# A change to a kernel

A Trainium2 kernel in raw Bass. Each change is traced through the code before it is run; then its result is given, and at the end why.

## The inputs

From the reference program:

~~~python
kernel_name = 'mk_recurrent_d2_jaxref_r8_6c4351'
~~~

The reference program's inputs, by name, type and shape:

~~~text
L0_attn_x: float32 [16, 512, 128]
L0_attn_x_proj_w: float32 [64, 128]
L0_attn_dt_proj_w: float32 [128, 32]
L0_attn_dt_proj_b: float32 [128]
L0_attn_A_log: float32 [128, 16]
L0_attn_D: float32 [128]
L0_attn_x_proj_b_w: float32 [64, 128]
L0_attn_dt_proj_b_w: float32 [128, 32]
L0_attn_dt_proj_b_b: float32 [128]
L0_attn_A_b_log: float32 [128, 16]
L0_attn_D_b: float32 [128]
L0_ffn_router_w: float32 [128, 8]
L0_ffn_w1: float32 [128, 512]
L0_ffn_b1: float32 [512]
L0_ffn_w2: float32 [512, 128]
L0_ffn_b2: float32 [128]
L1_attn_W_in: float32 [384, 128]
L1_attn_W_zxbcdt: float32 [772, 128]
L1_attn_conv_w: float32 [512, 4]
L1_attn_conv_b: float32 [512]
L1_attn_dt_bias: float32 [4]
L1_attn_A_log: float32 [4]
L1_attn_D_param: float32 [4]
L1_attn_norm_pre_w: float32 [128]
L1_attn_norm_gated_w: float32 [256]
L1_attn_W_out: float32 [128, 256]
L1_ffn_wqkv: float32 [2, 128, 1536]
L1_ffn_q_scale: float32 [2, 64]
L1_ffn_k_scale: float32 [2, 64]
L1_ffn_wo: float32 [2, 512, 128]
L1_ffn_ln_g: float32 [2, 128]
L1_ffn_ln_b: float32 [2, 128]
L1_ffn_w1: float32 [2, 128, 682]
L1_ffn_b1: float32 [2, 682]
L1_ffn_w2: float32 [2, 341, 128]
L1_ffn_b2: float32 [2, 128]
~~~

## The kernel

This version passes the check below. Parts that the changes do not touch are left out, as marked.

~~~python
from contextlib import ExitStack
import numpy as np
import concourse.bass as bass
from concourse import mybir
F32 = mybir.dt.float32
BF16 = mybir.dt.bfloat16
I32 = mybir.dt.int32
ALU = mybir.AluOpType
ACT = mybir.ActivationFunctionType
AX = mybir.AxisListType
NB, T, D = 16, 512, 128
P = 128
NT = T // P
# ... lines 14 to 16 left out
HM, PM, DI = 4, 64, 256
TAPS = 4
HA, DH, INNER = 8, 64, 512
# ... lines 20 to 34 left out
TABLES = ("cosq", "sinq", "cosk", "sink")
# ... lines 36 to 43 left out
A_JOBS = ([("xT", "a_xT", 1), ("mean", "a_xn", 1), ("var", "a_ln", 1), ("dlow", "a_dlow", 1),
           ("bc0", "a_bcr", 1), ("bc1", "a_bcr", 2), ("z0", "a_zrel", 1), ("z1", "a_zrel", 2), ("router", "a_rd", 1)]
          + [(f"up{m}", "a_h1", m + 1) for m in range(4)] + [("rbc", "a_rbc", 1)]
# ... lines 47 to 56 stand in the diff
UNITS = [(half, g) for half in range(2) for g in range(HA // 2)]
NU = len(UNITS)
UNIT = 4
LAG_T, LAG_V = 2, 3
UNITS_END = UNIT + NU + LAG_V
for _l in range(NL):
    for _s in range(UNITS_END):
        _n = _s - UNIT
        if _s < NT:
            B_JOBS += [(f"q{_l}{_s}", "t_sin", 8 * _l + 2 * _s + 1), (f"k{_l}{_s}", "t_sin", 8 * _l + 2 * _s + 2)]
            B_JOBS += [(f"v{_l}{_w}", "t_v", 7 * _l + _w) for _w in (2 * _s + 1, 2 * _s + 2) if _w < NW]
        if 2 <= _s < 2 + NT:
            B_JOBS += [(f"qt{_l}{_s - 2}", "t_q", 8 * _l + 2 * _s - 2), (f"kt{_l}{_s - 2}", "t_k", 4 * _l + _s - 1)]
        if 0 <= _n < NU:
            B_JOBS += [(f"S{_l}_{_n}", "t_sub", NU * _l + _n + 1)]
        if LAG_T <= _n < NU + LAG_T:
            B_JOBS += [(f"PT{_l}_{_n - LAG_T}", "t_PT", NU * _l + _n - LAG_T + 1)]
    B_JOBS += [(f"wo{_l}", "f_xa", _l + 1), (f"lmean{_l}", "f_xr", _l + 1), (f"lvar{_l}", "f_ln", _l + 1)]
# ... lines 75 to 93 stand in the diff
            return a0 + (slot - b0) * (a1 - a0) // (b1 - b0)
PER = dict(load=16, store=16, a_mid=2, a_bch=2, a_bcr=2, a_zabs=2, a_zrel=2, a_top=4, a_h1=4, a_down=4,
           a_dA=2 * NS, a_Cs=2 * NS, a_bx=2 * NS, a_h=2 * NS, a_hc=2 * NS, a_yacc=2 * NS,
           m_xs=4, m_sz=2, m_ea=3, m_ld=4, m_L=4, m_M=4, m_Ce=3, m_xdt=2, m_sttmp=2, m_st=3, m_y2=2, m_y3=2,
           m_ysq=2, t_xs=2 * NL, f_xs=2 * NL, t_v=7 * NL, t_k=4 * NL, t_r=4 * NL, t_rln=4 * NL, t_clip=4 * NL, t_oT=4 * NL,
# ... lines 99 to 104 left out
def build(nc, x, wpack, cpack, mask, tables, taps, rowpack, out):
    ctx = ExitStack()
    with ctx:
# ... lines 108 to 110 left out
        def sem(name):
            if name not in sems:
                sems[name] = ctx.enter_context(nc.semaphore(name))
            return sems[name]
        def step(name, i, k=None):
            per = PER.get(name, 1)
            return sem(name), i * per + (per if k is None else k)
        def later(i):
            return not isinstance(i, int) or i > 0
        def before(name, i, k=None):
            per = PER.get(name, 1)
            return sem(name), i * per + ((per if k is None else k) - per)
        banks = [ctx.enter_context(nc.psum_tensor(f"bank{b}", [P, 512], F32)) for b in range(8)]
        y_acc, o_acc = banks[2], banks[7]
# ... lines 125 to 130 left out
        def bank(ring, job):
            return place(ring, job)[0]
# ... lines 133 to 138 left out
        def used(ring, job, i):
            return later(i) or not reader(ring, job)[1]
        def vacant(ring, job, i):
            (_, name, k), earlier = reader(ring, job)
            return before(name, i, k) if earlier else step(name, i, k)
        def full(ring, job):
            return sem(f"{ring}bank{place(ring, job)[1]}_full")
        def filled(ring, job, i):
            _, b, k, per = place(ring, job)
            return sem(f"{ring}bank{b}_full"), i * per + k + 1
# ... lines 149 to 153 left out
        def c(name, a=0, b=None, rows=slice(0, P)):
            at, n = COFF[name]
            return C[rows, at + a:at + (n if b is None else b)]
        ident = c("ident")
# ... lines 158 to 168 left out
        wz_f, wdt_f = w("mwz"), w("mwdt")
        wout_f = w("wout").rearrange("p (g n) -> p g n", g=2)
        wc_f = sb("wc_f", [TAPS, 512])
# ... lines 172 to 192 left out
        xn2 = sb("xn2", [T])
        rsB = sb("rsB", [T])
        xs0 = sb("xs0", [T + 1])
        hpad = sb("hpad", [T + 3])
# ... lines 197 to 218 left out
        vt = sb("vt", [NW - 1, INNER])
        Pm = sb("Pm", [3, T])
# ... lines 221 to 225 left out
        sq = Pm
        xsA, x2, xo = xs0, x1b, xa
        gl, ha = on, kT
        big1 = kT[:, :, :].rearrange("p q (h l) -> p q h l", h=HM)
        big2 = oT[:, :, :].rearrange("p q (h l) -> p q h l", h=HM)
        xbc, sz, y3 = vt[:, 0:4], vt[:, 4:6], PT
# ... lines 232 to 238 stand in the diff
        dtb_row = rows_b[:, 0:16]
        alog_row = rows_b[:, 16:32]
        def over(ap, n):
            return ap.unsqueeze(2).to_broadcast([ap.shape[0], ap.shape[1], n])
        def each(ap, n):
            return ap.unsqueeze(1).to_broadcast([ap.shape[0], n, ap.shape[1]])
        def wait_alone(e, name, i, k=None):
            per = PER.get(name, 1)
            value = i * per + (per if k is None else k)
            if not isinstance(i, int):
                value = e.snap(value)
# ... lines 250 to 253 left out
        def share(stage):
            at = [next(stage)]
            def upto(slot):
                while at[0] <= slot:
                    at[0] = next(stage, DONE)
# ... lines 259 to 264 stand in the diff
        def alone(stage):
            share(stage)(DONE - 1)
# ... lines 267 to 279 stand in the diff
            sp.dma_start(W[:, :], wpack).then_inc(sem("weights"), 16)
            sp.dma_start(C[:, :], cpack).then_inc(sem("consts"), 16)
            sp.dma_start(Pm[:, :, :].rearrange("p a b -> p (a b)")[:, 0:640], mask).then_inc(sem("mask"), 16)
            for l in range(NL):
                sp.dma_start(rot[:, l], tables).then_inc(sem("tables"), 16)
            sp.dma_start(tmp1[:, 0, :], rowpack[32:32 + T].partition_broadcast(P)).then_inc(sem("scales"), 16)
            sp.dma_start(wc_f[:, :, :], taps.partition_broadcast(P)).then_inc(sem("taps"), 16)
            sp.dma_start(rows_b[:, :], rowpack[0:32].partition_broadcast(P)).then_inc(sem("rows"), 16)
            def prologue(i):
                yield PRO
                if later(i):
                    sp.wait_ge(*before("a_xT", i))
                src = x_v[i] if isinstance(i, int) else x_v[bass.ds(i, 1)].rearrange("b p q d -> (b p) q d")
                sp.dma_start(x_tok[:, :, :], src).then_inc(sem("load"), 16)
            def scan(i):
# ... lines 295 to 306 stand in the diff
            mm = nc.tensor.matmul
            pe.wait_ge(sem("setup"), SETUP)
            def prologue(i):
                yield PRO
                pe.wait_ge(*step("load", i))
                if used("A", "xT", i):
                    pe.wait_ge(*vacant("A", "xT", i))
                b = bank("A", "xT")
                for q in range(NT):
                    last = nc.tensor.transpose(b[:, q * P:(q + 1) * P], x_tok[:, q, :], ident)
                last.then_inc(full("A", "xT"), 1)
                yield PRO + 1
                pe.wait_ge(*step("a_xT", i))
                if used("A", "mean", i):
                    pe.wait_ge(*vacant("A", "mean", i))
                b = bank("A", "mean")
                mm(b[:, :], centre[:, :], xT[:, :], start=True, stop=True).then_inc(full("A", "mean"), 1)
                yield PRO + 2
                pe.wait_ge(*step("a_xsq", i))
                if used("A", "var", i):
                    pe.wait_ge(*vacant("A", "var", i))
                b = bank("A", "var")
                mm(b[:, :], inv128[:, :], xsq[:, :], start=True, stop=True).then_inc(full("A", "var"), 1)
                yield PRO + 3
                pe.wait_ge(*step("a_xn", i))
                if used("A", "dlow", i):
                    pe.wait_ge(*vacant("A", "dlow", i))
                b = bank("A", "dlow")
                mm(b[0:64, :], w("wdelta"), xn[:, :], start=True, stop=True).then_inc(full("A", "dlow"), 1)
                for d in range(2):
                    if used("A", f"bc{d}", i):
                        pe.wait_ge(*vacant("A", f"bc{d}", i))
                    b = bank("A", f"bc{d}")
                    mm(b[0:96, :], w("wbc", 96 * d, 96 * d + 96), xn[:, :],
                       start=True, stop=True).then_inc(full("A", f"bc{d}"), 1)
                yield PRO + 4
                pe.wait_ge(*step("a_dlow", i))
                for d in range(2):
                    r = slice(RK * d, RK * d + RK)
                    if used("A", f"z{d}", i):
                        pe.wait_ge(*vacant("A", f"z{d}", i))
                    b = bank("A", f"z{d}")
                    mm(b[:, :], w("dtw", rows=r), dlow[r, :], start=True, stop=True).then_inc(full("A", f"z{d}"), 1)
                if used("A", "router", i):
                    pe.wait_ge(*vacant("A", "router", i))
# ... lines 352 to 354 left out
                last.then_inc(full("A", "router"), 1)
# ... lines 356 to 383 left out
            def scan(i):
                def accumulate(k):
                    pe.wait_ge(*step("a_hc", i, k + 1))
                    if k == 0:
                        pe.wait_ge(*step("a_fo", i))
                    mm(y_acc[:, :], ident, hc[:, k % 2, :], start=(k == 0), stop=(k == 2 * NS - 1))\
                        .then_inc(sem("a_yacc"), 1)
                yield SCAN
                pe.wait_ge(*step("a_parts", i))
                for k in range(2 * NS):
                    yield SCAN + k
                    d, s = k // NS, k % NS
                    for name, o in (("B", 0), ("C", NS)):
                        if used("A", f"{name}{k}", i):
                            pe.wait_ge(*vacant("A", f"{name}{k}", i))
                        b = bank("A", f"{name}{k}")
                        mm(b[:, :], sel16[0:96, o + s:o + s + 1].to_broadcast([96, P]), parts[0:96, d, :], start=True, stop=True)\
                            .then_inc(full("A", f"{name}{k}"), 1)
                    if k >= 2:
                        accumulate(k - 2)
                yield A_END
                accumulate(2 * NS - 2)
                accumulate(2 * NS - 1)
            def norm_sum(ring, job, i, weights, rhs):
                if used(ring, job, i):
                    pe.wait_ge(*vacant(ring, job, i))
                b = bank(ring, job)
                mm(b[:, :], weights, rhs, start=True, stop=True).then_inc(full(ring, job), 1)
            def head(i):
# ... lines 413 to 419 left out
                pe.wait_ge(*step("m_xn", i))
# ... lines 421 to 426 left out
                pe.wait_ge(*step("m_h", i))
                if used("A", "mdt", i):
                    pe.wait_ge(*vacant("A", "mdt", i))
# ... lines 430 to 433 left out
                last.then_inc(full("A", "mdt"), 1)
                yield HEAD + 6
                pe.wait_ge(*step("m_dta", i))
                if used("A", "acs", i):
                    pe.wait_ge(*vacant("A", "acs", i))
                b = bank("A", "acs")
                mm(b[:, 0:16], c("tri"), dta[:, :], start=True, stop=True).then_inc(full("A", "acs"), 1)
                yield HEAD + 7
                pe.wait_ge(*step("m_acs", i))
                if used("A", "acl", i):
# ... lines 444 to 464 stand in the diff
                        pe.wait_ge(*vacant("B", f"ab{q}", i))
                    b = bank("B", f"ab{q}")
                    for h in range(HM):
                        n = q * HM + h
# ... lines 469 to 475 stand in the diff
                b = bank("B", "G")
                for q in range(NT):
                    ts = slice(q * P, (q + 1) * P)
                    last = mm(b[:, ts], xbc[:, 2, ts], xbc[:, 3, ts], start=True, stop=True)
# ... lines 480 to 493 stand in the diff
                    if used("B", f"st{q}", i):
                        pe.wait_ge(*vacant("B", f"st{q}", i))
# ... lines 496 to 502 stand in the diff
                for g in range(2):
                    if used("B", f"y{g}", i):
                        pe.wait_ge(*vacant("B", f"y{g}", i))
                    b = bank("B", f"y{g}")
                    for q in range(NT):
                        for hh in range(2):
                            h = 2 * g + hh
                            dst = b[hh * PM:(hh + 1) * PM, q * P:(q + 1) * P]
                            last = mm(dst, xdt[:, q, h, :], big2[:, q, h, :], start=True, stop=(q == 0))
# ... lines 512 to 518 stand in the diff
                for g in range(2):
                    pe.wait_ge(*step("m_ysq", i, g + 1))
                    last = mm(b[:, :], inv256[:, :], tmp2[:, g, :], start=(g == 0), stop=(g == 1))
                last.then_inc(full("B", "yss"), 1)
                if used("B", "mo", i):
                    pe.wait_ge(*vacant("B", "mo", i))
                b = bank("B", "mo")
                for g in range(2):
                    last = mm(b[:, :], wout_f[:, g, :], y3[:, g, :], start=(g == 0), stop=(g == 1))
                last.then_inc(full("B", "mo"), 1)
                for l in range(NL):
# ... lines 530 to 532 left out
                    pe.wait_ge(*step("t_xs", i, 2 * l + 2))
# ... lines 534 to 539 left out
                    def channel_major(s):
                        for kind, name in enumerate(("qt", "kt")):
                            pe.wait_ge(*step("t_qk", i, 8 * l + 2 * s + kind + 1))
                            if used("B", f"{name}{l}{s}", i):
                                pe.wait_ge(*vacant("B", f"{name}{l}{s}", i))
# ... lines 545 to 548 left out
                            last.then_inc(full("B", f"{name}{l}{s}"), 1)
                    def scores(n):
# ... lines 551 to 554 left out
                        if used("B", f"S{l}_{n}", i):
                            pe.wait_ge(*vacant("B", f"S{l}_{n}", i))
# ... lines 557 to 564 left out
                        last.then_inc(full("B", f"S{l}_{n}"), 1)
                    def turn(n):
                        pe.wait_ge(*step("t_P", i, NU * l + n + 1))
                        if used("B", f"PT{l}_{n}", i):
                            pe.wait_ge(*vacant("B", f"PT{l}_{n}", i))
                        b = bank("B", f"PT{l}_{n}")
                        for wi in range(4):
                            last = nc.tensor.transpose(b[:, wi * P:(wi + 1) * P], Pm[:, n % 3, wi * P:(wi + 1) * P], ident)
                        last.then_inc(full("B", f"PT{l}_{n}"), 1)
                    def weigh(n):
# ... lines 575 to 577 left out
                            pe.wait_ge(*step("t_v", i, 7 * l + (3 if half == 0 else 7)))
                        if n % 2 == 0:
# ... lines 580 to 586 stand in the diff
                                h = 2 * g + hh
                                to = (n % 2) * 256 + wi * WIN
                                last = mm(o_acc[hh * DH:(hh + 1) * DH, to:to + WIN],
# ... lines 590 to 592 left out
                    for s in range(UNITS_END):
# ... lines 594 to 606 left out
                    pe.wait_ge(*step("t_oT", i, 4 * l + 4))
                    if used("B", f"wo{l}", i):
                        pe.wait_ge(*vacant("B", f"wo{l}", i))
# ... lines 610 to 612 left out
                    last.then_inc(full("B", f"wo{l}"), 1)
# ... lines 614 to 621 left out
                    for m, (at, n) in enumerate(HT):
                        for kind, o in (("fg", HID), ("fa", 0)):
                            if used("B", f"{kind}{l}{m}", i):
                                pe.wait_ge(*vacant("B", f"{kind}{l}{m}", i))
                            b = bank("B", f"{kind}{l}{m}")
                            mm(b[0:n, :], w(f"w1_{l}", o + at, o + at + n), tmp1[:, 1, :], start=True, stop=True)\
                                .then_inc(full("B", f"{kind}{l}{m}"), 1)
                    yield at_l + UNITS_END + 4
                    if used("B", f"fd{l}", i):
                        pe.wait_ge(*vacant("B", f"fd{l}", i))
                    b = bank("B", f"fd{l}")
                    for m, (at, n) in enumerate(HT):
                        pe.wait_ge(*step("f_ha", i, 3 * l + m + 1))
# ... lines 635 to 649 stand in the diff
            act.wait_ge(sem("weights"), 16)
            act.wait_ge(sem("rows"), 16)
            def tables():
                nc.scalar.preload_act_table_set("natural_log_exp_and_others")
            def shifted(dst, src, name, after, i, k):
                act.wait_ge(*step(after, i, k))
                nc.scalar.copy(dst[0:64, 0:T], src[0:64, :]).then_inc(sem(name), 1)
                nc.scalar.copy(dst[64:P, 1:T + 1], src[64:P, :]).then_inc(sem(name), 1)
            tables()
            f(neg_a[:, :], w("alog"), ACT.Exp).then_inc(sem("expA"), 1)
            f(neg_am[:, :], alog_row, ACT.Exp).then_inc(sem("expA"), 1)
            act.wait_ge(sem("setup"), SETUP)
            def prologue(i):
# ... lines 663 to 665 left out
                if later(i):
                    act.wait_ge(*before("a_x1", i))
                nc.scalar.copy(xT[:, :], b[:, :]).then_inc(sem("a_xT"), 1)
# ... lines 669 to 671 left out
                if later(i):
                    act.wait_ge(*before("m_h", i))
# ... lines 674 to 679 left out
                f(rstd[:, :], xsq[:, :], ACT.Exp, scale=-0.5).then_inc(sem("a_rstd"), 1)
# ... lines 681 to 683 left out
                nc.scalar.copy(dlow[0:64, :], b[0:64, :]).then_inc(sem("a_dlow"), 1)
                for d in range(2):
                    act.wait_ge(*filled("A", f"bc{d}", i))
                    b = bank("A", f"bc{d}")
                    nc.scalar.copy(parts[0:96, d, :], b[0:96, :]).then_inc(sem("a_bch"), 1)
# ... lines 689 to 696 left out
                f(ez[:, :, :], ez[:, :, :], ACT.Exp, scale=-1.0).then_inc(sem("a_ez"), 1)
# ... lines 698 to 700 left out
                f(rt[:, 1], rt[:, 0], ACT.Exp).then_inc(sem("a_re"), 1)
# ... lines 702 to 712 left out
                nc.scalar.copy(rbc[:, :], b[:, :]).then_inc(sem("a_rbc"), 1)
# ... lines 714 to 717 left out
            def scan(i):
                yield SCAN
                act.wait_ge(*step("a_delta", i))
                for k in range(2 * NS):
                    yield SCAN + k
                    if k >= 2:
                        act.wait_ge(*step("a_h", i, k - 1))
                    f(dA[:, k % 2, :], delta[:, k // NS, :], ACT.Exp, scale=neg_a[:, k:k + 1])\
                        .then_inc(sem("a_dA"), 1)
                    act.wait_ge(*filled("A", f"C{k}", i))
                    b = bank("A", f"C{k}")
                    if k >= 2:
                        act.wait_ge(*step("a_hc", i, k - 1))
                    nc.scalar.copy(Cs[:, k % 2, :], b[:, :]).then_inc(sem("a_Cs"), 1)
            def head(i):
                yield HEAD
                act.wait_ge(*filled("A", "hmean", i))
                b = bank("A", "hmean")
                f(xsq[:, :], b[:, :], ACT.Square).then_inc(sem("m_xsq"), 1)
                yield HEAD + 1
                act.wait_ge(*filled("A", "hvar", i))
                b = bank("A", "hvar")
                f(xsq[:, :], b[:, :], ACT.Ln, bias=col_eps[:, 0:1]).then_inc(sem("m_ln"), 1)
                act.wait_ge(*step("m_ln", i))
                f(xsq[:, :], xsq[:, :], ACT.Exp, scale=-0.5).then_inc(sem("m_r"), 1)
                yield HEAD + 2
                act.wait_ge(*step("m_q", i))
                f(xc[:, :], mq[:, :], ACT.Square).then_inc(sem("m_qsq"), 1)
                yield HEAD + 3
                act.wait_ge(*filled("A", "mss", i))
                b = bank("A", "mss")
                f(xsq[:, :], b[:, :], ACT.Ln, bias=col_eps[:, 0:1]).then_inc(sem("m_qln"), 1)
                act.wait_ge(*step("m_qln", i))
                f(xsq[:, :], xsq[:, :], ACT.Exp, scale=-0.5).then_inc(sem("m_qr"), 1)
                yield HEAD + 5
                act.wait_ge(*step("m_dtz", i))
                f(dtk[:, 1], dtk[:, 0], ACT.Abs).then_inc(sem("m_dabs"), 1)
                act.wait_ge(*step("m_dabs", i))
                f(dtk[:, 2], dtk[:, 1], ACT.Exp, scale=-1.0).then_inc(sem("m_dez"), 1)
                act.wait_ge(*step("m_dez", i))
                f(dtk[:, 3], dtk[:, 2], ACT.Ln, bias=col_one[:, 0:1]).then_inc(sem("m_dln"), 1)
                yield HEAD + 7
                act.wait_ge(*filled("A", "acl", i))
                b = bank("A", "acl")
# ... lines 762 to 775 stand in the diff
                for t in range(2):
                    act.wait_ge(*filled("B", f"mz{t}", i))
# ... lines 778 to 800 stand in the diff
                act.wait_ge(*step("m_yln", i))
                f(rsB[:, :], rsB[:, :], ACT.Exp, scale=-0.5).then_inc(sem("m_yr"), 1)
                for l in range(NL):
                    at_l = LAYER + l * LAYER_SLOTS
                    for s in range(UNITS_END):
                        yield at_l + s
                        n = s - UNIT
                        if s < NT:
# ... lines 809 to 814 left out
                            for at in (2 * s + 1, 2 * s + 2):
                                if at < NW:
                                    act.wait_ge(*filled("B", f"v{l}{at}", i))
                                    b = bank("B", f"v{l}{at}")
                                    nc.scalar.copy(vt[:, at - 1, :], b[:, :]).then_inc(sem("t_v"), 1)
# ... lines 820 to 822 left out
                            f(rqk[:, s], rqk[:, s], ACT.Exp, scale=-0.5).then_inc(sem("t_r"), 1)
# ... lines 824 to 835 left out
                        if LAG_T <= n < NU + LAG_T:
# ... lines 837 to 841 left out
                            nc.scalar.copy(PT[:, k % 2, :], b[:, :]).then_inc(sem("t_PT"), 1)
                        if 0 <= n < NU:
                            act.wait_ge(*step("t_sub", i, NU * l + n + 1))
                            f(Pm[:, n % 3, :], Pm[:, n % 3, :], ACT.Exp).then_inc(sem("t_exp"), 1)
                        if LAG_V <= n < NU + LAG_V and (n - LAG_V) % 2 == 1:
# ... lines 847 to 849 left out
                            nc.scalar.copy(oT[:, g - 1:g + 1, half * 256:(half + 1) * 256],
                                           o_acc[:, :].rearrange("p (g t) -> p g t", g=2)).then_inc(sem("t_oT"), 1)
# ... lines 852 to 862 left out
                    f(rsB[:, :], rsB[:, :], ACT.Exp, scale=-0.5).then_inc(sem("f_r"), 1)
# ... lines 864 to 871 left out
                    tables()
                    yield at_l + UNITS_END + 4
                    if l + 1 < NL:
                        shifted(xs0, yB, "t_xs", "f_y", i, l + 1)
# ... lines 876 to 889 stand in the diff
            steps = [0]
            def done(ins):
# ... lines 892 to 904 left out
            dve.wait_ge(sem("tables"), 16 * NL)
# ... lines 906 to 927 left out
            def prologue(i):
# ... lines 929 to 991 left out
            def scan(i):
                yield SCAN
                dve.wait_ge(*step("a_u", i))
                for k in range(2 * NS):
                    yield SCAN + k
                    d = k // NS
                    dve.wait_ge(*filled("A", f"B{k}", i))
                    b = bank("A", f"B{k}")
                    v.tensor_tensor(bx[:, k % 2, :], u[:, d, :], b[:, :], ALU.mult).then_inc(sem("a_bx"), 1)
                    dve.wait_ge(*step("a_bx", i, k + 1))
                    dve.wait_ge(*step("a_dA", i, k + 1))
                    if k >= 2:
                        dve.wait_ge(*step("a_hc", i, k - 1))
                    o, a, b = hst[:, k % 2, :], dA[:, k % 2, :], bx[:, k % 2, :]
                    if d:
                        o, a, b = o[:, ::-1], a[:, ::-1], b[:, ::-1]
                    v.tensor_tensor_scan(o, a, b, 0.0, ALU.mult, ALU.add).then_inc(sem("a_h"), 1)
                yield A_END
                dve.wait_ge(*step("a_yacc", i))
                v.scalar_tensor_tensor(out=ys[:, :], in0=xn[:, :], scalar=dsum[:, 0:1], in1=y_acc[:, :],
                                       op0=ALU.mult, op1=ALU.add).then_inc(sem("a_y"), 1)
                dve.wait_ge(*step("a_y", i))
                dve.wait_ge(*step("a_gate", i))
                v.tensor_tensor(ys[:, :], ys[:, :], gate[:, :], ALU.mult).then_inc(sem("a_yg"), 1)
                dve.wait_ge(*step("a_yg", i))
                if later(i):
                    dve.wait_ge(*before("m_x1b", i))
                v.tensor_tensor(x1[:, :], xT[:, :], ys[:, :], ALU.add).then_inc(sem("a_x1"), 1)
            def head(i):
# ... lines 1021 to 1023 left out
                v.tensor_tensor(xn2[:, :], b[:, :], xsq[:, :], ALU.mult).then_inc(sem("m_xn"), 1)
# ... lines 1025 to 1033 left out
                v.tensor_tensor(hpad[:, 3:3 + T], mq[:, :], xsq[:, :], ALU.mult).then_inc(sem("m_h"), 1)
# ... lines 1035 to 1058 left out
                yield HEAD + 6
# ... lines 1060 to 1062 left out
                yield HEAD + 7
                dve.wait_ge(*filled("A", "acl", i))
                b = bank("A", "acl")
# ... lines 1066 to 1074 stand in the diff
                        n = q * HM + h
# ... lines 1076 to 1087 stand in the diff
                    dts = dt[:, :].rearrange("p (q h) -> p q h", q=NT)[:, :, 2 * g:2 * g + 2]
                    v.tensor_tensor(xdt[:, :, 2 * g:2 * g + 2, :],
                                    b[:, :].rearrange("p (q h d) -> p q h d", q=NT, h=2),
                                    dts.unsqueeze(3).to_broadcast([P, NT, 2, PM]), ALU.mult)\
                        .then_inc(sem("m_xdt"), 1)
# ... lines 1093 to 1100 stand in the diff
                    add = b[:, 0:256].rearrange("p (h d) -> p h d", h=HM)
                    if q == 0:
                        v.tensor_copy(st[:, 0], add).then_inc(sem("m_st"), 1)
                    else:
                        dve.wait_ge(*step("m_st", i, q))
                        v.tensor_tensor(sttmp[:, :, :], st[:, q - 1], over(etot[:, q * HM:(q + 1) * HM], PM), ALU.mult)\
# ... lines 1107 to 1119 stand in the diff
                v.tensor_tensor(tmp1[:, 0, :], b[:, :], rsB[:, :], ALU.mult).then_inc(sem("m_sm1"), 1)
                for l in range(NL):
                    xin = xn2 if l == 0 else yB
                    at_l = LAYER + l * LAYER_SLOTS
# ... lines 1124 to 1126 left out
                    for s in range(UNITS_END):
                        yield at_l + s
                        n = s - UNIT
                        if s < NT:
                            for kind, name in enumerate(("q", "k")):
# ... lines 1132 to 1138 left out
                                v.tensor_tensor(tmp1[:, kind, :].rearrange("p (h d) -> p h d", h=HA), heads,
                                                each(rot[:, l, 2 * kind, s, :], HA), ALU.mult).then_inc(sem("t_cos"), 1)
# ... lines 1141 to 1173 left out
                    if l == 0:
                        if later(i):
                            dve.wait_ge(*before("store", i))
# ... lines 1177 to 1193 left out
                    yield at_l + UNITS_END + 4
# ... lines 1195 to 1198 left out
                yield B_END
                dve.wait_ge(*step("g2", i))
# ... lines 1201 to 1207 stand in the diff
            pool.wait_ge(sem("setup"), SETUP)
            prior = []
            def prologue(i):
                yield PRO + 4
                pool.wait_ge(*step("a_mid", i))
                if prior:
                    pool.wait_ge(*prior[-1])
                g_.tensor_tensor(parts[64:96, :, :], bcr[64:96, :, :], parts[64:96, :, :], ALU.subtract)\
                    .then_inc(sem("a_parts"), 1)
                prior.append(step("a_parts", i))
            def scan(i):
                prior.clear()
                for k in range(2 * NS):
                    yield SCAN + k
                    pool.wait_ge(*step("a_h", i, k + 1))
                    pool.wait_ge(*step("a_Cs", i, k + 1))
                    if k >= 2:
                        pool.wait_ge(*step("a_yacc", i, k - 1))
                    if prior:
                        pool.wait_ge(*prior[-1])
                    g_.tensor_tensor(hc[:, k % 2, :], hst[:, k % 2, :], Cs[:, k % 2, :], ALU.mult)\
                        .then_inc(sem("a_hc"), 1)
                    prior.append(step("a_hc", i, k + 1))
            def head(i):
                prior.clear()
                yield HEAD + 2
                pool.wait_ge(*step("m_t1", i))
                pool.wait_ge(*step("m_t2", i))
                if prior:
# ... lines 1237 to 1245 stand in the diff
                        pool.wait_ge(*prior[-1])
# ... lines 1247 to 1253 stand in the diff
                    pool.wait_ge(*prior[-1])
                g_.tensor_tensor(xdd[:, :, :, :].rearrange("p q h d -> p (q h) d"),
# ... lines 1256 to 1262 stand in the diff
                    if prior:
# ... lines 1264 to 1270 stand in the diff
                g_.tensor_tensor(sm[:, :], tmp1[:, 0, :], mq[:, :], ALU.add).then_inc(sem("m_sm"), 1)
                prior.append(step("m_sm", i))
                for l in range(NL):
                    for s in range(UNITS_END):
                        yield LAYER + l * LAYER_SLOTS + s
# ... lines 1276 to 1295 left out
                        if 1 <= n < NU + 1:
                            k = n - 1
                            pool.wait_ge(*step("t_rinv", i, NU * l + k + 1))
                            pool.wait_ge(*prior[-1])
# ... lines 1300 to 1306 stand in the diff
    def put(name, a):
# ... lines 1308 to 1310 left out
    put("ident", np.eye(P, dtype=np.float32))
    put("tri", (r[:, None] <= r[None, :]).astype(np.float32))
    last = np.zeros((P, P), np.float32)
# ... lines 1314 to 1333 left out
    tables = np.zeros((P, len(TABLES), NT, DH), np.float32)
# ... lines 1335 to 1394 left out
def kernel(**inputs):
# ... lines 1396 to 1399 left out
    cp, mask, tables = shape_constants()
# ... lines 1401 to 1407 left out
~~~

## The check

Each version is built for the chip and then run in the instruction-level simulator with its race detector on. The run must end, and the outputs must be finite and agree with the reference within bounds. A version can fail by a data race, a semaphore race, a deadlock, NaN or inf, wrong values, a read of memory that it has not written, or a refusal by the build. The simulator fills memory that was never written with NaN and refuses most reads of bytes that still belong to an earlier tile. The race detector takes semaphore waits and drains, with what follows from them, as order. Queue order serves between TensorE's matmuls and transposes, except in the row-tile case below; on another engine it does not order a compute instruction's write after an earlier compute instruction's read, whatever the distance. It also counts as data races, when nothing orders them, two engines on one PSUM bank and 32-partition quadrant, reads included; two matmuls from different row tiles of one tiling mode into one bank and quadrant; and two Pool instructions in which different Q7 cores both read or both write the same 16 partitions, the cores being counted from each operand's start partition. A wait on an engine's compute instruction covers its earlier compute instructions. Most reads of SBUF or PSUM bytes last written under another tensor's name are refused, padding included.

## Change 1, to the kernel above

~~~diff
--- before.py
+++ after.py
@@ -47,10 +47,9 @@
           + [job for k in range(2 * NS) for job in ((f"B{k}", "a_bx", k + 1), (f"C{k}", "a_Cs", k + 1))]
           + [("hmean", "m_xn", 1), ("hvar", "m_ln", 1), ("mq", "m_t1", 1), ("mqr", "m_t2", 1), ("mss", "m_qln", 1),
              ("mdt", "m_dtz", 1), ("acs", "m_acs", 1), ("acl", "m_dlast", 1)])
-B_JOBS = ([(f"cx{t}", "m_xs", t + 1) for t in range(4)] + [(f"mz{t}", "m_sz", t + 1) for t in range(2)]
-          + [("ab0", "m_ld", 1)]
-          + [(f"ab{q}", "m_ea", q) for q in range(1, NT)]
-          + [("G", "m_G", 1), ("bt", "m_bt", 1), ("xt0", "m_xdt", 1), ("xt1", "m_xdt", 2)]
+B_JOBS = ([("ab0", "m_ld", 1)] + [(f"ab{q}", "m_ea", q) for q in range(1, NT)]
+          + [(f"cx{t}", "m_xs", t + 1) for t in range(4)] + [(f"mz{t}", "m_sz", t + 1) for t in range(2)]
+          + [("G", "m_M", 4), ("bt", "m_bt", 1), ("xt0", "m_xdt", 1), ("xt1", "m_xdt", 2)]
           + [(f"st{q}", "m_st", q + 1) for q in range(NT - 1)]
           + [("y0", "m_y2", 1), ("y1", "m_y2", 2), ("yss", "m_yln", 1), ("mo", "m_sm1", 1)])
 NW = T // WIN
@@ -75,19 +74,18 @@
     for _m in range(3):
         B_JOBS += [(f"fg{_l}{_m}", "f_gl", 3 * _l + _m + 1), (f"fa{_l}{_m}", "f_ha", 3 * _l + _m + 1)]
     B_JOBS += [(f"fd{_l}", "f_y", _l + 1)]
-B_JOBS += [("xo", "xo", 1)]
 SCAN = 0
 A_END = SCAN + 2 * NS
 HEAD = A_END + 1
 PRO = HEAD + 8
 A_SLOTS = PRO + 9
-LAYER = 10
+LAYER = 11
 LAYER_SLOTS = UNITS_END + 5
 B_END = LAYER + NL * LAYER_SLOTS
 B_SLOTS = B_END + 2
 DONE = A_SLOTS + B_SLOTS
-PACE = [(0, 0), (LAYER, 15), (LAYER + UNITS_END, 26), (LAYER + LAYER_SLOTS, HEAD), (LAYER + LAYER_SLOTS + 8, PRO),
-        (B_END - 1, A_SLOTS), (B_SLOTS, A_SLOTS)]
+PACE = [(0, 2), (LAYER, 16), (LAYER + UNITS_END, 28), (LAYER + LAYER_SLOTS, HEAD), (LAYER + LAYER_SLOTS + 5, PRO),
+        (LAYER + LAYER_SLOTS + UNITS_END, A_SLOTS - 1), (B_END, A_SLOTS - 1), (B_SLOTS, A_SLOTS)]
 def pace(slot):
     for (b0, a0), (b1, a1) in zip(PACE, PACE[1:]):
         if b0 <= slot <= b1:
@@ -232,7 +230,6 @@
         xdt = xdt_b[:, :, :].rearrange("p a (b h d) -> p (a b) h d", b=2, h=HM)
         xdd = xdd_b[:, :, :].rearrange("p a (b h d) -> p (a b) h d", b=2, h=HM)
         btok = Pm[:, 0, :].rearrange("p (q n) -> p q n", q=NT)
-        Gm = Pm[:, 1, :].rearrange("p (q n) -> p q n", q=NT)
         onf = on[:, :, :].rearrange("p a b -> p (a b)")
         st = onf[:, 0:768].rearrange("p (q h d) -> p q h d", q=3, h=HM)
         sttmp = onf[:, 768:1024].rearrange("p (h d) -> p h d", h=HM)
@@ -259,6 +256,7 @@
             return upto
         def both(stage_a, stage_b):
             a, b = share(stage_a), share(stage_b)
+            a(pace(0) - 1)
             for slot in range(B_SLOTS):
                 b(slot)
                 a(pace(slot + 1) - 1)
@@ -267,13 +265,14 @@
         def chain(*stages):
             for stage in stages:
                 yield from stage
-        def run(e, prologue, scan, head, stage_b):
+        def run(e, prologue, scan, head, stage_b, finish):
             alone(chain(prologue(0), scan(0), head(0), prologue(1)))
-            both(chain(scan(1), head(1), prologue(2)), stage_b(0))
+            both(chain(scan(1), head(1), prologue(2)), stage_b(0, None))
             with e.Fori(2, NB - 1) as i:
-                both(chain(scan(i), head(i), prologue(e.snap(i + 1))), stage_b(e.snap(i - 1)))
-            both(chain(scan(NB - 1), head(NB - 1)), stage_b(NB - 2))
-            alone(stage_b(NB - 1))
+                both(chain(scan(i), head(i), prologue(e.snap(i + 1))), stage_b(e.snap(i - 1), e.snap(i - 2)))
+            both(chain(scan(NB - 1), head(NB - 1)), stage_b(NB - 2, NB - 3))
+            alone(stage_b(NB - 1, NB - 2))
+            finish(NB - 1)
         block = ctx.enter_context(nc.Block())
         @block.sync
         def _(sp):
@@ -295,12 +294,15 @@
                 yield A_END
             def head(i):
                 yield HEAD
-            def stage_b(i):
-                yield B_END + 1
+            def stage_b(i, ended):
+                yield 2
+                if ended is not None:
+                    finish(ended)
+            def finish(i):
                 sp.wait_ge(*step("xo", i))
                 dst = out_v[i] if isinstance(i, int) else out_v[bass.ds(i, 1)].rearrange("b p q d -> (b p) q d")
                 sp.dma_start(dst, xo[:, :].rearrange("p (q d) -> p q d", q=NT)).then_inc(sem("store"), 16)
-            run(sp, prologue, scan, head, stage_b)
+            run(sp, prologue, scan, head, stage_b, finish)
             sp.wait_ge(sem("store"), NB * 16)
         @block.tensor
         def _(pe):
@@ -444,21 +446,9 @@
                     pe.wait_ge(*vacant("A", "acl", i))
                 b = bank("A", "acl")
                 mm(b[:, 0:16], c("lastrow"), acs[:, :], start=True, stop=True).then_inc(full("A", "acl"), 1)
-            def stage_b(i):
-                pe.wait_ge(*step("m_h", i))
-                for t in range(4):
-                    yield t // 2
-                    if used("B", f"cx{t}", i):
-                        pe.wait_ge(*vacant("B", f"cx{t}", i))
-                    b = bank("B", f"cx{t}")
-                    for k in range(TAPS):
-                        last = mm(b[:, :], wc_f[:, k, t * P:(t + 1) * P], hpad[:, k:k + T],
-                                  start=(k == 0), stop=(k == TAPS - 1))
-                    last.then_inc(full("B", f"cx{t}"), 1)
-                for t in range(2):
-                    norm_sum("B", f"mz{t}", i, wz_f[:, t * P:(t + 1) * P], hpad[:, 3:3 + T])
+            def stage_b(i, ended):
                 for q in range(NT):
-                    yield 3 + q // 2
+                    yield q // 2
                     if q == 0:
                         pe.wait_ge(*step("m_acs", i))
                     if used("B", f"ab{q}", i):
@@ -469,7 +459,21 @@
                         last = mm(b[:, h * P:(h + 1) * P], acs[:, n:n + 1].to_broadcast([P, P]), ident,
                                   start=True, stop=True)
                     last.then_inc(full("B", f"ab{q}"), 1)
-                yield 5
+                pe.wait_ge(*step("m_h", i))
+                for t in range(4):
+                    yield 2 + t
+                    if t == 0 and ended is not None:
+                        finish(ended)
+                    if used("B", f"cx{t}", i):
+                        pe.wait_ge(*vacant("B", f"cx{t}", i))
+                    b = bank("B", f"cx{t}")
+                    for k in range(TAPS):
+                        last = mm(b[:, :], wc_f[:, k, t * P:(t + 1) * P], hpad[:, k:k + T],
+                                  start=(k == 0), stop=(k == TAPS - 1))
+                    last.then_inc(full("B", f"cx{t}"), 1)
+                for t in range(2):
+                    norm_sum("B", f"mz{t}", i, wz_f[:, t * P:(t + 1) * P], hpad[:, 3:3 + T])
+                yield 6
                 pe.wait_ge(*step("m_xs", i))
                 if used("B", "G", i):
                     pe.wait_ge(*vacant("B", "G", i))
@@ -480,14 +484,14 @@
                 last.then_inc(full("B", "G"), 1)
                 for job, t in (("bt", 2), ("xt0", 0), ("xt1", 1)):
                     if job == "xt0":
-                        yield 6
+                        yield 7
                     if used("B", job, i):
                         pe.wait_ge(*vacant("B", job, i))
                     b = bank("B", job)
                     for q in range(NT):
                         last = nc.tensor.transpose(b[:, q * P:(q + 1) * P], xbc[:, t, q * P:(q + 1) * P], ident)
                     last.then_inc(full("B", job), 1)
-                yield 7
+                yield 8
                 pe.wait_ge(*step("m_bt", i))
                 pe.wait_ge(*step("m_xdd", i))
                 for q in range(3):
@@ -496,7 +500,7 @@
                     b = bank("B", f"st{q}")
                     mm(b[:, 0:256], btok[:, q, :], xdd[:, q, :, :], start=True, stop=True)\
                         .then_inc(full("B", f"st{q}"), 1)
-                yield 8
+                yield 9
                 pe.wait_ge(*step("m_M", i))
                 pe.wait_ge(*step("m_Ce", i))
                 pe.wait_ge(*step("m_st", i))
@@ -512,7 +516,7 @@
                             if q > 0:
                                 last = mm(dst, st[:, q - 1, h, :], big1[:, q, h, :], start=False, stop=True)
                     last.then_inc(full("B", f"y{g}"), 1)
-                yield 9
+                yield 10
                 if used("B", "yss", i):
                     pe.wait_ge(*vacant("B", "yss", i))
                 b = bank("B", "yss")
@@ -580,7 +584,7 @@
                             if l or n:
                                 pe.wait_ge(*step("t_oT", i, 4 * l + n // 2))
                             elif later(i):
-                                pe.wait_ge(*before("t_oT", i))
+                                pe.wait_ge(*before("xo", i))
                         for wi in range(4):
                             at = 4 * half + wi
                             for hh in range(2):
@@ -635,15 +639,12 @@
                         last = mm(b[:, :], w(f"w2_{l}", m * D, m * D + D, rows=slice(0, n)), ha[0:n, m, :],
                                   start=(m == 0), stop=(m == 2))
                     last.then_inc(full("B", f"fd{l}"), 1)
-                yield B_END + 1
+            def finish(i):
                 pe.wait_ge(*step("x2", i))
-                if used("B", "xo", i):
-                    pe.wait_ge(*vacant("B", "xo", i))
-                b = bank("B", "xo")
                 for q in range(NT):
-                    last = nc.tensor.transpose(b[:, q * P:(q + 1) * P], x2[:, q * P:(q + 1) * P], ident)
-                last.then_inc(full("B", "xo"), 1)
-            run(pe, prologue, scan, head, stage_b)
+                    last = nc.tensor.transpose(o_acc[:, q * P:(q + 1) * P], x2[:, q * P:(q + 1) * P], ident)
+                last.then_inc(sem("xo_full"), 1)
+            run(pe, prologue, scan, head, stage_b, finish)
         @block.scalar
         def _(act):
             f = nc.scalar.activation
@@ -762,14 +763,22 @@
                 f(etot[:, :], b[:, 0:16], ACT.Exp).then_inc(sem("m_etot"), 1)
                 act.wait_ge(*step("m_dlast", i))
                 f(decay[:, :], dlast[:, :], ACT.Exp).then_inc(sem("m_decay"), 1)
-            def stage_b(i):
+            def stage_b(i, ended):
+                for q in range(NT):
+                    yield q // 2
+                    act.wait_ge(*step("m_ld", i, q + 1))
+                    f(big2[:, q], big2[:, q], ACT.Exp).then_inc(sem("m_L"), 1)
+                    if q > 0:
+                        act.wait_ge(*filled("B", f"ab{q}", i))
+                        b = bank("B", f"ab{q}")
+                        f(big1[:, q], b[:, :].rearrange("p (h l) -> p h l", h=HM), ACT.Exp).then_inc(sem("m_ea"), 1)
+                yield 2
+                if ended is not None:
+                    finish(ended)
                 act.wait_ge(*step("a_x1", i))
-                if later(i):
-                    act.wait_ge(*before("x2", i))
                 nc.scalar.copy(x1b[:, :], x1[:, :]).then_inc(sem("m_x1b"), 1)
-                shifted(xs0, xn2, "t_xs", "m_xn", i, 1)
                 for t in range(4):
-                    yield 1
+                    yield 5
                     act.wait_ge(*filled("B", f"cx{t}", i))
                     b = bank("B", f"cx{t}")
                     f(xbc[:, t, :], b[:, :], ACT.Silu, bias=w("convb", t, t + 1)).then_inc(sem("m_xs"), 1)
@@ -778,23 +787,16 @@
                     b = bank("B", f"mz{t}")
                     f(sz[:, t, :], b[:, :], ACT.Silu).then_inc(sem("m_sz"), 1)
                 tables()
-                for q in range(NT):
-                    yield 3 + q // 2
-                    act.wait_ge(*step("m_ld", i, q + 1))
-                    f(big2[:, q], big2[:, q], ACT.Exp).then_inc(sem("m_L"), 1)
-                    if q > 0:
-                        act.wait_ge(*filled("B", f"ab{q}", i))
-                        b = bank("B", f"ab{q}")
-                        f(big1[:, q], b[:, :].rearrange("p (h l) -> p h l", h=HM), ACT.Exp).then_inc(sem("m_ea"), 1)
                 yield 6
+                shifted(xs0, xn2, "t_xs", "m_xn", i, 1)
                 act.wait_ge(*filled("B", "bt", i))
                 b = bank("B", "bt")
                 nc.scalar.copy(btok[:, :, :], b[:, :].rearrange("p (q n) -> p q n", q=NT)).then_inc(sem("m_bt"), 1)
-                yield 8
+                yield 9
                 for g in range(2):
                     act.wait_ge(*step("m_y3", i, g + 1))
                     f(tmp2[:, g, :], y3[:, g, :], ACT.Square).then_inc(sem("m_ysq"), 1)
-                yield 9
+                yield 10
                 act.wait_ge(*filled("B", "yss", i))
                 b = bank("B", "yss")
                 f(rsB[:, :], b[:, :], ACT.Ln, bias=col_eps[:, 0:1]).then_inc(sem("m_yln"), 1)
@@ -876,14 +878,12 @@
                 yield B_END
                 act.wait_ge(*step("f_y", i, NL))
                 f(tmp2[:, 0, :], yB[:, :], ACT.Silu).then_inc(sem("g2"), 1)
-                tables()
-                yield B_END + 1
-                act.wait_ge(*filled("B", "xo", i))
-                b = bank("B", "xo")
+            def finish(i):
+                act.wait_ge(*step("xo_full", i))
                 if later(i):
                     act.wait_ge(*before("store", i))
-                nc.scalar.copy(xo[:, :], b[:, :]).then_inc(sem("xo"), 1)
-            run(act, prologue, scan, head, stage_b)
+                nc.scalar.copy(xo[:, :], o_acc[:, :]).then_inc(sem("xo"), 1)
+            run(act, prologue, scan, head, stage_b, finish)
         @block.vector
         def _(dve):
             v = nc.vector
@@ -1066,9 +1066,9 @@
                 dve.wait_ge(*step("m_etot", i))
                 dve.wait_ge(*step("m_acs", i))
                 v.tensor_tensor(dlast[:, :], b[:, 0:16], acs[:, :], ALU.subtract).then_inc(sem("m_dlast"), 1)
-            def stage_b(i):
+            def stage_b(i, ended):
                 for q in range(NT):
-                    yield 3 + q // 2
+                    yield q // 2
                     dve.wait_ge(*filled("B", f"ab{q}", i))
                     b = bank("B", f"ab{q}")
                     for h in range(HM):
@@ -1076,12 +1076,12 @@
                         last = v.tensor_scalar(big2[:, q, h, :], b[:, h * P:(h + 1) * P], acs[:, n:n + 1], 0.0,
                                                ALU.subtract, ALU.min)
                     last.then_inc(sem("m_ld"), 1)
-                yield 5
+                yield 6
                 dve.wait_ge(*filled("B", "G", i))
                 b = bank("B", "G")
-                v.tensor_tensor(Gm[:, :, :], b[:, :].rearrange("p (q l) -> p q l", q=NT), each(c("tri"), NT),
-                                ALU.mult).then_inc(sem("m_G"), 1)
-                yield 6
+                G = b[:, :].rearrange("p (q l) -> p q l", q=NT)
+                v.tensor_tensor(G, G, each(c("tri"), NT), ALU.mult).then_inc(sem("m_G"), 1)
+                yield 7
                 for g in range(2):
                     dve.wait_ge(*filled("B", f"xt{g}", i))
                     b = bank("B", f"xt{g}")
@@ -1093,8 +1093,8 @@
                 dve.wait_ge(*step("m_G", i))
                 for q in range(NT):
                     dve.wait_ge(*step("m_L", i, q + 1))
-                    v.tensor_tensor(big2[:, q], big2[:, q], each(Gm[:, q, :], HM), ALU.mult).then_inc(sem("m_M"), 1)
-                yield 7
+                    v.tensor_tensor(big2[:, q], big2[:, q], each(G[:, q, :], HM), ALU.mult).then_inc(sem("m_M"), 1)
+                yield 8
                 for q in range(NT - 1):
                     dve.wait_ge(*filled("B", f"st{q}", i))
                     b = bank("B", f"st{q}")
@@ -1107,13 +1107,13 @@
                             .then_inc(sem("m_sttmp"), 1)
                         dve.wait_ge(*step("m_sttmp", i, q))
                         v.tensor_tensor(st[:, q], sttmp[:, :, :], add, ALU.add).then_inc(sem("m_st"), 1)
-                yield 8
+                yield 9
                 for g in range(2):
                     dve.wait_ge(*filled("B", f"y{g}", i))
                     b = bank("B", f"y{g}")
                     v.scalar_tensor_tensor(out=tmp1[:, g, :], in0=xbc[:, g, :], scalar=w("mD", g, g + 1), in1=b[:, :],
                                            op0=ALU.mult, op1=ALU.add).then_inc(sem("m_y2"), 1)
-                yield 9
+                yield 10
                 dve.wait_ge(*filled("B", "mo", i))
                 b = bank("B", "mo")
                 dve.wait_ge(*step("m_yr", i))
@@ -1201,7 +1201,9 @@
                 v.tensor_tensor(tmp1[:, 0, :], sm[:, :], tmp2[:, 0, :], ALU.mult).then_inc(sem("x2a"), 1)
                 dve.wait_ge(*step("x2a", i))
                 v.tensor_tensor(x2[:, :], x1b[:, :], tmp1[:, 0, :], ALU.add).then_inc(sem("x2"), 1)
-            run(dve, prologue, scan, head, stage_b)
+            def finish(i):
+                pass
+            run(dve, prologue, scan, head, stage_b, finish)
         @block.gpsimd
         def _(pool):
             g_ = nc.gpsimd
@@ -1237,9 +1239,10 @@
                     pool.wait_ge(*prior[-1])
                 g_.tensor_tensor(mq[:, :], xc[:, :], xsq[:, :], ALU.add).then_inc(sem("m_q"), 1)
                 prior.append(step("m_q", i))
-            def stage_b(i):
+            def stage_b(i, ended):
                 prior.clear()
-                yield 5
+                yield 6
+                pool.wait_ge(*step("m_xs", i, 4))
                 for q in range(1, NT):
                     pool.wait_ge(*step("m_ea", i, q))
                     if prior:
@@ -1247,7 +1250,7 @@
                     g_.tensor_tensor(big1[:, q], big1[:, q], each(xbc[:, 3, q * P:(q + 1) * P], HM), ALU.mult)\
                         .then_inc(sem("m_Ce"), 1)
                     prior.append(step("m_Ce", i, q))
-                yield 6
+                yield 7
                 pool.wait_ge(*step("m_xdt", i))
                 pool.wait_ge(*step("m_decay", i))
                 if prior:
@@ -1256,7 +1259,7 @@
                                  xdt[:, :, :, :].rearrange("p q h d -> p (q h) d"), over(decay[:, :], PM), ALU.mult)\
                     .then_inc(sem("m_xdd"), 1)
                 prior.append(step("m_xdd", i))
-                yield 8
+                yield 9
                 for g in range(2):
                     pool.wait_ge(*step("m_y2", i, g + 1))
                     pool.wait_ge(*step("m_sz", i, g + 1))
@@ -1264,7 +1267,7 @@
                         pool.wait_ge(*prior[-1])
                     g_.tensor_tensor(y3[:, g, :], tmp1[:, g, :], sz[:, g, :], ALU.mult).then_inc(sem("m_y3"), 1)
                     prior.append(step("m_y3", i, g + 1))
-                yield 9
+                yield 10
                 pool.wait_ge(*step("m_sm1", i))
                 if prior:
                     pool.wait_ge(*prior[-1])
@@ -1300,7 +1303,9 @@
                             windows = Pm[:, k % 3, :].rearrange("p (w j) -> p w j", w=4)
                             g_.tensor_tensor(windows, windows, over(rinv[:, k % 2, :], P), ALU.mult).then_inc(sem("t_P"), 1)
                             prior.append(step("t_P", i, NU * l + k + 1))
-            run(pool, prologue, scan, head, stage_b)
+            def finish(i):
+                pass
+            run(pool, prologue, scan, head, stage_b, finish)
 SETUP = 7 + 4 + 3 + 2 + TAPS + 1 + 2 + len(TABLES) * NL
 def shape_constants():
     cp = np.zeros((P, CCOLS), np.float32)
~~~

### Trace

1. The hunks in order.
 - B_JOBS: ab0..3 move ahead of cx/mz, G is released by ("m_M", 4) instead of m_G, and job xo is dropped.
 - LAYER goes 10 to 11, and PACE now starts at (0, 2).
 - `Gm` (Pm[:,1]) is removed.
 - `both` first runs `a(pace(0) - 1)`. `run` passes `ended` and calls `finish` last.
 - SP: the store moves to `finish`, slot 2 of the next stage_b.
 - PE: ab goes to slots 0-1, finish and cx/mz to 2-5, G to 6, later slots +1. The output transposes go to o_acc (bank 7) with semaphore xo_full, and the first weigh waits on xo.
 - ACT: L/ea goes to slots 0-1, finish then x1b to slot 2, Silu to 5, shifted to 6. The x2 wait and the tail `tables()` go.
 - DVE: m_ld moves to slots 0-1, and G is masked in PSUM in place.
 - Pool: slots shift and a wait on m_xs 4 is added.

2. Trip counts of the deferred finish. stage_b(0, None) has none. The loop i=2..14 runs stage_b(1..13) with finish(0..12). After it come stage_b(14, 13), stage_b(15, 14) and finish(15). Images 0..15 are each finished once, on SP, PE and ACT alike. The store count therefore reaches 16*16, which matches `NB * 16`.

3. Does o_acc collide between transposes and attention? In finish(j), PE writes bank 7 after `step("x2", j)`. Its last attention reader is ACT's t_oT copy of stage j, and PE already waited `step("t_oT", i, 4 * l + 4)` before wo. ACT copies after xo_full >= j+1 and increments xo. The first weigh of stage j+1 waits `before("xo", i)`, which is (j+1)*1+0 = j+1, exactly reached by xo of image j. That finish is at slot 2, weigh far beyond slot 11. For stage 0, `later(0)` is false and no finish precedes it. Closed for both race and deadlock.

4. Is x1b overwritten before the transposes read it? `x2 ... = ... x1b`, and ACT's new image copies `x1b <- x1` with the x2 wait removed. ACT runs finish(ended) just above it: the wait on xo_full follows PE's transposes, which follow x2. So both the DVE use and the PE reads of x2 are complete. Closed by `act.wait_ge(*step("xo_full", i))`. The later x2 addition reads x1b on DVE after g2, an ACT increment that covers the earlier copy.

5. Is xa (xo) overwritten before it is stored? At l == 0 DVE waits `before("store", i)`, that is 16*i, which the store of image i-1 supplies. SP issues it at slot 2, after xo from ACT's slot 2. ACT's own write to xo follows x2 through PE, so the residual work of that image on DVE is over. The order store, then the layer's reuse of xa, holds.

6. ab now comes first, before finish. big2 is oT and big1 is kT, also ha. DVE writes big2 at slot 0. The last read of oT is PE's wo of layer NL-1 in the previous stage; the norms, FFN, f_y and g2 all hang on that output, and DVE waited on g2 at the end of the previous stage. ACT writes big1 at slot 0, q=1: the last reader is PE's fd on ha, and ACT waited `step("f_y", i, NL)` before g2. Both are ordered without finish. acs is present because PE waits m_acs and DVE follows the ab fill.

7. DVE tmp1: x2 reads tmp1[:,0], and the next write printed for that stage is y2 at slot 9. DVE does not rely on queue order: y's fill comes from PE after PE's slot 2 wait on x2. Likewise ACT's tmp2 write at slot 9 follows finish at slot 2, hence x2a's read.

8. ab banks are read by DVE (m_ld) and then by ACT (m_ea). ACT waits m_ld q+1 before reading ab{q}, so there is no simultaneous access to the bank. Release by m_ea q covers both reads, and ab0 has only the DVE reader. Increments: m_ld 4, m_L 4, m_ea 3, as PER for m_ea and m_L says.

9. In-place G. `v.tensor_tensor(G, G, each(c("tri"), NT), ALU.mult)` has one PSUM input and one SBUF input, and the output is fp32. The Trainium skill's PSUM page allows VectorE 4-byte writes and at most one PSUM tensor input; both hold, here and in `big2 * G`. The read of the masked G waits `step("m_G", i)`. Elements are written where they are read, with no shift. Nothing else printed uses Gm.

10. Does holding G until m_M 4 lock the ring? The ring's bank list is in left-out lines. Eight banks less y_acc (2) and o_acc (7) leave six for the two rings; banks 0, 1 and 3..6 would give B four, but no printed line fixes that. With four: ab 0-3, cx 4-7, mz 8-9, G 10, bt 11, xt0 12, xt1 13, st0 14. st0 reuses G's bank and needs m_M 4; DVE reaches that after xt0 and xt1, which occupy banks 0 and 1 freed by m_sz. No cycle. With three, xt1 would need G's bank while DVE waits for xt1 before M: a cycle. This remains the one conditional point.

11. Early ring progress, four banks. PE's cx0 needs m_ld 1, and cx1..3 need m_ea 1..3, made at ACT slots 0-1. mz0 needs m_xs 1 from ACT slot 5; PE reaches mz in slot 5 having issued A work to pace(5)-1, which is what ACT needs to get there. G needs m_xs 3 and bt m_xs 4. No engine waits on a later slot. ab of the next stage waits on the FFN jobs of the previous one, already issued.

12. Pool reads xbc[:,3] at slot 6. m_ea no longer implies Silu done, but `pool.wait_ge(*step("m_xs", i, 4))` is added. m_xdt and m_y2 chains keep their waits.

13. shifted at slot 6 reads xn2 and writes xs0; PE needs t_xs only at LAYER = 11. The next head's write of xn2 has left-out waits, but starts around slot LAYER+LAYER_SLOTS, after layer 0 consumed t_xs. x1's rewrite waits `before("m_x1b", i)`, made at slot 2 of stage_b, while A_END comes much later. No cycle.

14. Pace: NU is 8, UNITS_END 15, LAYER_SLOTS 20. With NL=2, B_END is 51 and breakpoints 0, 11, 26, 31, 36, 46, 51, 53 rise. The generators' yields (0,0,1,1,2..10) are nondecreasing. `a(1)` ahead of b(0) is the same on every engine.

15. Tail `tables()` removed after Silu: the next Exp needs another set. The Trainium skill's ScalarE page says a back-end pass puts a load before every activation that needs one, and the code's Silu calls have no preload either. This bears on time rather than values.

16. Weighing: no ordering hole appears. The riskiest new access is the x1b copy against deferred transposes, closed by the xo_full wait in finish. The residual doubt is the unseen ring size of step 10. The forecast is a pass.

Verdict before the run: it passes the check (chance of passing: 83 in 100).

### Result

The version passed the check.

## Why change 1 passed

A near version failed with a data race:

~~~text
RaceCondition: Single-core race (core 0)
WRITE(vt) without proper synchronization with prior op READ(vt) which is Pool instruction #1375, but this WRITE is only synchronized with Pool instructions through #1374.
Prior Instruction I-11128 :  PL TensorTensor wait:S[m_ea]>=46 out=[dt.float32@kT_set+512:[[2048, 128], [1, 512]]] in=[dt.float32@kT_set+512:[[2048, 128], [1, 512]], dt.float32@vt_set+1664:[[3584, 128], [0, 4], [1, 128]]] op=AluOpType.mult  update:S[m_Ce]++1
[cut]
~~~

From that version to this one:

~~~diff
--- before.py
+++ after.py
@@ -1243,4 +1243,5 @@
                 prior.clear()
                 yield 6
+                pool.wait_ge(*step("m_xs", i, 4))
                 for q in range(1, NT):
                     pool.wait_ge(*step("m_ea", i, q))
~~~

The riskiest place is Pool's read of `xbc[:, 3, ...]` in the `m_Ce` loop. `xbc` is `vt[:, 0:4]`, and ACT's `ACT.Silu` writes it. Before the change ACT issued the four Silu instructions ahead of the `big1` Exp, so Pool's wait on `m_ea` covered them too: by the check's rule, a wait on an engine's compute instruction covers its earlier compute instructions. The change puts the Exp at slots 0-1 and the Silu at slot 5. `m_ea` then says nothing about `xbc`. What restores the order is `pool.wait_ge(*step("m_xs", i, 4))`, value 4i+4, met after the fourth Silu.

The near version lacks just that line. Its message names Pool's read: `S[m_ea]>=46` is 15*3+1, so image 15, q=1, and `vt_set+1664` is 3*512+128, so `xbc[:, 3]` at q=1. A write to `vt` was ordered only after Pool #1374, not #1375. The writer is cut off; likely it is ACT's Silu of the same image, because later `vt` writes follow `m_Ce` through PE. Pool would then take stale `xbc`, not merely overlap.

The reused o_acc, `x1b` and `xa` are ordered through `xo_full`, `xo` and `store`.

On a chip. No chip run of this version is shown, and a pass in the simulator leaves that open.

The trace in hindsight. The forecast was right. Step 12 decided it: it saw that `m_ea` no longer implies Silu done and closed the read with the added `m_xs` wait, the line whose absence the near run punishes. Step 16 ranked the `x1b` copy as riskiest instead, though that is closed as well. Steps 10 and 11 rested on a guessed four-bank B ring, and steps 13 and 14 on left-out lines for the next head's waits and NL=2. The pass settles step 10's doubt: holding G until `m_M` 4 does not deadlock the ring in use.

To carry over. When instructions on one engine are reordered, check each wait elsewhere on the moved instruction's semaphore for data that it covered only because the producer used to be issued earlier. Here Pool needed its own wait on `m_xs`.
